# A change to a kernel

A Trainium2 kernel in raw Bass. Each change is traced through the code before it is run; then its result is given, and at the end why.

## The inputs

From the reference program:

~~~python
kernel_name = 'mk_seq_postln_d2_jaxref_r8_47fc44'
~~~

The reference program's inputs, by name, type and shape:

~~~text
L0_attn_hidden_states: float32 [4, 256, 256]
L0_attn_Wq: float32 [3072, 256]
L0_attn_Wk: float32 [3072, 256]
L0_attn_Wv: float32 [2048, 256]
L0_attn_Wo: float32 [256, 2048]
L0_ffn_W1: float32 [1024, 256]
L0_ffn_W2: float32 [256, 1024]
L0_ffn_W3: float32 [1024, 256]
L1_attn_norm1_w: float32 [256]
L1_attn_wq: float32 [256, 128]
L1_attn_wk: float32 [256, 128]
L1_attn_wv: float32 [256, 256]
L1_attn_w_ig: float32 [256, 8]
L1_attn_b_ig: float32 [8]
L1_attn_w_fg: float32 [256, 8]
L1_attn_b_fg: float32 [8]
L1_attn_w_og: float32 [256, 256]
L1_attn_mh_w: float32 [256]
L1_attn_w_out: float32 [256, 256]
L1_attn_norm2_w: float32 [256]
L1_attn_w_gate: float32 [256, 1024]
L1_attn_w_up: float32 [256, 1024]
L1_attn_w_down: float32 [1024, 256]
L1_ffn_w_gate: int8 [256, 1024]
L1_ffn_w_up: int8 [256, 1024]
L1_ffn_w_down: int8 [1024, 256]
L1_ffn_s_gate: float32 [1024]
L1_ffn_s_up: float32 [1024]
L1_ffn_s_down: float32 [256]
~~~

## The kernel

This version passes the check below. Parts that the changes do not touch are left out, as marked.

~~~python
import math
import numpy as np
import concourse.bass as bass
from concourse import mybir
from contextlib import ExitStack
F32 = mybir.dt.float32
F32R = mybir.dt.float32r
I8 = mybir.dt.int8
ACT = mybir.ActivationFunctionType
ALU = mybir.AluOpType
AX = mybir.AxisListType
P = 128
# ... lines 13 to 20 left out
PIECE = 512
# ... lines 22 to 27 left out
def attention(nc, keep, x_tok, x_T, w_att, w_ffn0, w2_raw, rope, ident_d, had_d):
# ... lines 29 to 32 left out
    for name in ("TB", "X"):
        keep[name] = both.enter_context(nc.psum_tensor(name, [P, 2 * S], F32))
    for name in ("out_ready", "acc_done"):
        keep[name] = both.enter_context(nc.semaphore(name))
    with ExitStack() as ctx:
# ... lines 38 to 72 left out
        SC = [pb("SC0", [P, TT, S]), keep["TB"][:, :].rearrange("p (t n) -> p t n", t=TT)]
# ... lines 74 to 77 left out
        LAST_OUT = (keep["X"], keep["TB"])
# ... lines 79 to 129 left out
        for step in (1, 2, 4):
            for i in range(FT):
                if not i & step:
                    a, b = place[i], place[i + step]
                    butterflies += [(spare, a, b, ALU.add), (b, a, b, ALU.subtract)]
# ... lines 135 to 159 left out
        def _(sp):
            def spill(s, k, i):
                scr, spilled = ((scr_q, spill_q), (scr_k, spill_k))[i]
                for part, src, done in ((0, rot_h, rope_hi), (1, rot_l, rope_lo)):
                    sp.wait_ge(done, 2 * s + i + 1)
                    for half in range(2):
                        sp.dma_start(scr[k % 2, 2 * part + half].rearrange("p j n -> j p n"),
                                     src[:, i, half, :].bitcast(F32)).then_inc(spilled, 16)
            def fill(s, k):
# ... lines 169 to 178 left out
                for dst, r in ((K2, 0), (K3, 2)):
                    for half in range(2):
                        sp.dma_start(dst[64 * half:64 * half + 64, par, :, :].bitcast(F32),
# ... lines 182 to 241 left out
        def _(pe):
# ... lines 243 to 298 left out
            def scores(s, k, j):
# ... lines 300 to 308 left out
                for t in range(TT):
# ... lines 310 to 317 left out
                    else:
                        r = slice(32 * j, 32 * j + 32)
                        for half in range(2):
                            qh, ql = Q2[r, 0, half, q], Q2[r, 0, 2 + half, q]
                            kh, kl = K2[r, 0, half, :], K2[r, 0, 2 + half, :]
                            pe.matmul(out, qh, kh, start=False, stop=False)
                            pe.matmul(out, qh, kl, start=False, stop=False)
                            last = pe.matmul(out, ql, kh, start=False, stop=(half == 1))
# ... lines 326 to 413 left out
            for _ in range(WARM):
# ... lines 415 to 464 left out
        def _(act):
# ... lines 466 to 565 left out
        def _(dve):
            def part(s, k, p):
                if p < 2:
# ... lines 569 to 574 left out
                    for f in range(2):
                        table = tables[:, p, f:f + 1, :].broadcast_to([P, 2, S])
# ... lines 577 to 599 left out
            def accumulate(s, k):
# ... lines 601 to 606 left out
                dve.tensor_tensor(xres[:, rows, :], OUT[:, :, :], xres[:, rows, :], ALU.add).then_inc(acc_done, 1)
# ... lines 608 to 690 left out
        def _(pool):
            def rotate(s, k, p):
# ... lines 693 to 697 left out
                pool.tensor_tensor(y[:, S:2 * S], c[:, S:2 * S], sn[:, 0:S], ALU.add).then_inc(rope_sum, 1)
# ... lines 699 to 771 left out
            for c in range(B - 2):
                pool.wait_ge(ln_aggr, TT * (c + 1))
                pool.tensor_scalar(vare[:, c, :], mv[:, c, :, 1], LN_EPS, None, ALU.add).then_inc(ln_var, 1)
# ... lines 775 to 785 left out
HM, DQ, DH = 8, 16, 32
CAP = 15.0
RMS_EPS = 1e-6
BIG = 1e30
LP = 5
C_N1, C_MH, C_N2, C_SG, C_SU, C_LO, C_SIGN = 0, 2, 4, 6, 14, 22, 23
N_COLS = 24
PAIR = 64 + DH + 1
WIDE = 96 + P
def layers(nc, keep, wl_d, wg_d, bg_d, cols_d, mask_d, wm_d, w8_d, sdown_d, out_d):
    xTh, xTl, WBh, WBl, xres, ident, stage, QKh, QKl = (
        keep[k] for k in ("xTh", "xTl", "WBh", "WBl", "xres", "ident", "stage", "QKh", "QKl"))
    with keep["both"], ExitStack() as ctx:
        def sb(name, shape, dt=F32):
            return ctx.enter_context(nc.sbuf_tensor(name, shape, dt))
        def pb(name, shape=(P, 512)):
            return ctx.enter_context(nc.psum_tensor(name, list(shape), F32))
        def sem(name):
            return ctx.enter_context(nc.semaphore(name))
        def halves(a):
            return [a[:, i, :, :].rearrange("p a (b d) -> p (a b) d", b=2) for i in range(2)]
        (WDh, fh), (WDl, fl) = halves(QKh), halves(QKl)
        WLh, WLl = sb("WLh", [P, LP, PIECE], F32R), sb("WLl", [P, LP, PIECE], F32R)
        WI = sb("WI", [P, 12, PIECE], F32R)
        gate_w = WI[:, :, :].rearrange("p a n -> p (a n)")[:, 12 * PIECE - 4 * KT * WIDE:]
        WGh, WGl = (gate_w[:, i * 2 * KT * WIDE:(i + 1) * 2 * KT * WIDE].rearrange("p (t g n) -> p t g n", t=KT, g=2)
                    for i in range(2))
        raw = sb("raw2", [P, RING, PIECE])
        raw8_words = raw[:, 0:3, :].rearrange("p a n -> p (a n)").bitcast(mybir.dt.int32)
        raw8 = raw8_words.bitcast(I8).rearrange("p (a n) -> p a n", n=PIECE)
        x1 = sb("x1", [P, B * TT, D])
        cols = sb("cols", [P, N_COLS])
        bg = sb("bg", [P, 2])
        bgs = sb("bgs", [P, 2])
        mask = sb("mask", [P, P])
        sdown = sb("sdown", [P, D])
        stats = sb("stats", [P, TT, 6])
        mv = sb("mv", [P, TT, 2])
        vare = sb("vare", [P, TT])
        rstd = sb("rstd", [P, TT])
        ssq = sb("ssq", [P, TT])
        mse = sb("mse", [P, TT])
        rrms = sb("rrms", [P, TT])
        mhalf = sb("mhalf", [P, TT * HM])
        xs = sb("xs", [P, TT, D])
        ga, gb = sb("ga", [P, 2, 384]), sb("gb", [P, 2, 384])
        q_hi = fh[:, 4:6, :].rearrange("p a d -> p (a d)")
        hTh, hTl = (a[:, 0, :].rearrange("p (t n) -> p t n", t=KT) for a in (WLh, WLl))
        V1 = sb("V1", [P, B, TT, HM, DH + 1])
        gt = sb("gt", [P, 2, S])
        rows = sb("rows", [P, 6 * S])
        cumS, gr, nm, ones, M = (rows[:, i * S:(i + 1) * S] for i in range(5))
        gcol = sb("gcol", [P, TT, P])
        enm = sb("enm", [P, TT, P])
        nn, n2, msq, hv, hsc = (sb(n, [P, TT * HM]) for n in ("nn", "n2", "msq", "hv", "hsc"))
        hraw = sb("hraw", [P, TT, HM * (DH + 1)])
        ho = sb("ho", [P, TT, D])
        stage1 = sb("stage1", [P, HM * 384])
        wg_f = stage1[:, 0:2 * KT * WIDE].rearrange("p (t g n) -> p t g n", t=KT, g=2)
        A = [a[:, :].rearrange("p (h n) -> p h n", h=HM) for a in (stage, stage1)]
        decay_buf = [ga[:, 0, :], ga[:, 1, :], rows[:, 768:1152], rows[:, 1152:1536]]
        weight_buf = [gb[:, 0, :], gb[:, 1, :], rows[:, 0:384], rows[:, 384:768]]
        og_v = x1[:, :, :].rearrange("p (c t) d -> p c t d", c=B)
        scr_m = nc.dram_tensor("scr_m", (B, 32, S + P), F32).ap()
        UG = [pb(f"UG{i}") for i in range(4)]
        OUTS = pb("OUTS", (P, 2, 512))
        TB, X = keep["TB"], keep["X"]
        names = """wl_in wg_in small_in consts_set wg_hi wg_split wl_hi wl_split int8_in int8_done wm_hi wm_split
            ln_stats ln_aggr ln_var rstd_ready x_new ssq_ready ms_ready rms_ready xs_ready xs_copied
            xt_ready xt_hi xt_split x_added scaled stored
            bgs_ready qk_ready qk_hi qk_split vog_ready v_taken og_ready gates_ready gates_tanh sp_ready
            chain_step m_ready nm_ready m_out masked_rows rows_ready gcol_ready enm_ready
            st_ready e_ready c_ready pv_ready vt_ready back_ready taken abs_ready nn_ready n2_ready n2_squared sq_ready msq_ready hv_ready
            hsc_ready hs_ready ho_ready hoT_ready hoT_hi hoT_split wo_ready x1_ready x1_mid""".split()
        s_ = {n: sem("l_" + n) for n in names}
        a_first = [sem(f"l_a_first{i}") for i in range(2)]
        a_half = [[sem(f"l_a_half{i}_{j}") for j in range(2)] for i in range(2)]
        quarter_in = a_half[0] + a_first
        wm_in = [sem(f"l_wm_in{i}") for i in range(RING)]
        ffn_sems = [{n: sem(f"f{i}_{n}") for n in ("up", "silu", "gated", "f_hi", "f_lo", "down")} for i in range(3)]
        xh_v = xTh[:, :, :].rearrange("p t (c n) -> p t c n", c=B)
        xl_v = xTl[:, :, :].rearrange("p t (c n) -> p t c n", c=B)
        res_v = xres[:, :, :].rearrange("p (c t) d -> p c t d", c=B)
        x1_v = x1[:, :, :].rearrange("p (c t) d -> p c t d", c=B)
        def settle(eng, *values):
            for v in values:
                if not isinstance(v, int):
                    eng.compute_val(v)
            eng.wait_ge(s_["small_in"], 16 * 4)
            return values
        def dve_stats(dve, k, c):
            l = N_LN[k] + c
            if k:
                added, = settle(dve, N_ADD[k] + c + 1)
                dve.wait_ge(s_["x_added"], added)
            for t in range(TT):
                dve.bn_stats(stats[:, t, :], res_v[:, c, t, :]).then_inc(s_["ln_stats"], 1)
            done, = settle(dve, 2 * l + 2) if k else (2 * l + 2,)
            dve.wait_ge(s_["ln_stats"], done)
            for t in range(TT):
                dve.bn_aggr(mv[:, t, :], stats[:, t, :]).then_inc(s_["ln_aggr"], 1)
        def pool_ln(pool, k, c):
            l = N_LN[k] + c
            done, = settle(pool, 2 * l + 2) if k else (2 * l + 2,)
            pool.wait_ge(s_["ln_aggr"], done)
            pool.tensor_scalar(vare[:, :], mv[:, :, 1], LN_EPS, None, ALU.add).then_inc(s_["ln_var"], 1)
            pool.wait_ge(s_["ln_var"], l + 1)
            pool.tensor_tensor(rstd[:, :], vare[:, :], mhalf[:, 0:TT], ALU.pow).then_inc(s_["rstd_ready"], 1)
        def dve_apply(dve, k, c):
            l = N_LN[k] + c
            dve.wait_ge(s_["rstd_ready"], l + 1)
            for t in range(TT):
                last = dve.tensor_scalar(res_v[:, c, t, :], res_v[:, c, t, :], mv[:, t, 0:1], rstd[:, t:t + 1],
                                         ALU.subtract, ALU.mult)
            last.then_inc(s_["x_new"], 1)
            if k == 3:
                read, new = settle(dve, N_T[3] + c, l + 1)
                dve.wait_ge(s_["xt_ready"], read)
                dve.wait_ge(s_["x_new"], new)
                dve.tensor_copy(xs[:, :, :], res_v[:, c, :, :]).then_inc(s_["xs_copied"], 1)
        def rms_src(k):
            return res_v if k == 1 else x1_v
        def act_ssq(act, k, c):
            x_done, read = settle(act, (N_LN[1] if k == 1 else 0) + c + 1, N_T[k] + c)
            act.wait_ge(s_["x_new" if k == 1 else "x1_ready"], x_done)
            act.wait_ge(s_["xt_ready"], read)
            for t in range(TT):
                last = act.activation(xs[:, t, :], rms_src(k)[:, c, t, :], ACT.Square, accum_out=ssq[:, t:t + 1])
            last.then_inc(s_["ssq_ready"], 1)
        def pool_rms(pool, k, c):
            m = N_RMS[k] + c
            done, = settle(pool, m + 1)
            pool.wait_ge(s_["ssq_ready"], done)
            pool.tensor_scalar(mse[:, :], ssq[:, :], 1.0 / D, RMS_EPS, ALU.mult, ALU.add).then_inc(s_["ms_ready"], 1)
            pool.wait_ge(s_["ms_ready"], m + 1)
            pool.tensor_tensor(rrms[:, :], mse[:, :], mhalf[:, 0:TT], ALU.pow).then_inc(s_["rms_ready"], 1)
        def dve_xs(dve, k, c):
            m = N_RMS[k] + c
            dve.wait_ge(s_["rms_ready"], m + 1)
            for t in range(TT):
                last = dve.tensor_scalar(xs[:, t, :], rms_src(k)[:, c, t, :], rrms[:, t:t + 1], None, ALU.mult)
            last.then_inc(s_["xs_ready"], 1)
        def pe_T(pe, k, c):
# ... lines 929 to 937 left out
            for f in range(KT):
                for t in range(TT):
                    src = xs[:, t, f * P:(f + 1) * P] if k else res_v[:, c, t, f * P:(f + 1) * P]
                    last = pe.transpose(TB[:, f * S + t * P:f * S + (t + 1) * P], src, ident[:, :])
            last.then_inc(s_["xt_ready"], 1)
        W_COL = {1: C_N1, 2: C_N2}
        def act_hi(act, k, c):
# ... lines 945 to 947 left out
            tb = TB[:, :].rearrange("p (t n) -> p t n", t=KT)
# ... lines 949 to 955 left out
        def dve_lo(dve, k, c):
            n = N_T[k] + c
            dve.wait_ge(s_["xt_hi"], n + 1)
            tb = TB[:, :].rearrange("p (t n) -> p t n", t=KT)
# ... lines 960 to 972 left out
        def w_up(kind, t, ht, which, hi=True):
# ... lines 974 to 976 left out
        def w_down(kind, ht, hi=True):
# ... lines 978 to 1088 left out
        def add_out(dve, kind, c):
# ... lines 1090 to 1094 left out
            if kind == 2:
                dve.wait_ge(s_["x_added"], N_ADD[4] + c)
                dve.wait_ge(s_["xt_ready"], N_T[3] + B)
                dve.tensor_tensor(xs[:, :, :], src, sdown[:, :].rearrange("p (a d) -> p a d", a=1).broadcast_to([P, TT, D]),
# ... lines 1099 to 1101 left out
            dve.tensor_tensor(res_v[:, c, :, :], src, res_v[:, c, :, :], ALU.add).then_inc(s_["x_added"], 1)
# ... lines 1103 to 1126 left out
        PAIRS = HM // 2
        def stack(c, i):
            return WI[:, 3 * c + i, :]
        heads_v = OUTS[:, :, :].rearrange("p t (h n) -> p t h n", h=HM)[:, :, :, 0:DH + 1]
        gate_sums = (X[:, 0:S], OUTS[:, 1, 0:S])
        hraw_v = hraw[:, :, :].rearrange("p t (h n) -> p t h n", h=HM)
# ... lines 1133 to 1168 left out
        def _(sp):
            sp.dma_start(cols[:, :], cols_d).then_inc(s_["small_in"], 16)
            sp.dma_start(bg[:, :], bg_d).then_inc(s_["small_in"], 16)
            sp.dma_start(mask[:, :], mask_d).then_inc(s_["small_in"], 16)
            sp.dma_start(sdown[:, :], sdown_d.broadcast_to([P, D])).then_inc(s_["small_in"], 16)
# ... lines 1174 to 1178 left out
            def m_first(quarter):
                at = slice(2 * quarter, 2 * quarter + 2)
                sp.dma_start(A[0][:, at, :], scr_m[0:1, at, :].broadcast_to([P, 2, S + P])).then_inc(quarter_in[quarter], 16)
            def m_rows(c, half):
                at = slice(4 * half, 4 * half + 4)
                if c > 1:
                    sp.wait_ge(s_["e_ready"], HM * (c - 2) + 4 * half + 4)
                sp.dma_start(A[c % 2][:, at, :], scr_m[c:c + 1, at, :].broadcast_to([P, 4, S + P])).then_inc(a_half[c % 2][half], 16)
# ... lines 1187 to 1192 left out
            sp.wait_ge(s_["m_ready"], 1)
            out_rows = scr_m.rearrange("c h n -> (c h) n")
            sp.dma_start(out_rows[:, 0:S], M[:, :]).then_inc(s_["m_out"], 16)
            sp.dma_start(out_rows[:, S:S + P], M[:, P:S]).then_inc(s_["m_out"], 16)
            sp.wait_ge(s_["m_out"], 32)
            for quarter in range(4):
                m_first(quarter)
            for c in range(1, B):
                for half in range(2):
                    m_rows(c, half)
# ... lines 1203 to 1209 left out
        def _(pe):
# ... lines 1211 to 1231 left out
            def project_qk(c):
                if c == 0:
                    pe.wait_ge(s_["wl_split"], LP - 1)
                for i in range(2):
                    if c:
                        pe.wait_ge(s_["qk_split"], 2 * c - 1 + i)
                    for n in range(2):
                        w = slice((2 * i + n) * P, (2 * i + n + 1) * P)
                        last = six(UG[i][:, n * S:(n + 1) * S], [(WLh[:, t, w], WLl[:, t, w]) for t in range(KT)],
                                   x_parts(c))
                    last.then_inc(s_["qk_ready"], 1)
            def project_vog(c):
                for t in range(TT):
                    if c:
                        pe.wait_ge(s_["og_ready"], 2 * (c - 1) + t + 1)
                    rows = slice(t * P, (t + 1) * P)
                    six(UG[2 + t][:, :], [(xh_v[:, f, c, rows], xl_v[:, f, c, rows]) for f in range(KT)],
                        [(WLh[:, 2 + f, :], WLl[:, 2 + f, :]) for f in range(KT)]).then_inc(s_["vog_ready"], 1)
            def project(c):
                project_qk(c)
                project_vog(c)
            def rows_T():
                pe.wait_ge(s_["nm_ready"], 1)
                for i, row in enumerate((gr, nm)):
                    for t in range(TT):
                        at = (2 * i + t) * P
                        last = pe.transpose(X[:, at:at + P], row[:, t * P:(t + 1) * P], ident[:, :])
                last.then_inc(s_["rows_ready"], 1)
            def scores(c, h):
                r, n = slice(32 * (h % 4), 32 * (h % 4) + 32), (h // 4) * S
                if h == 0:
                    pe.wait_ge(s_["qk_split"], 2 * B if c == 0 else 2 * (c + 1))
                if c or h >= 2:
                    pe.wait_ge(s_["c_ready"], HM * c + h - 1)
                bank = UG[h % 2]
                for keys, q, out in ((n, slice(n, n + S), bank[:, 0:S]), (n + P, slice(n + P, n + S), bank[:, S:S + P])):
                    pe.matmul(out, stack(c, 1)[r, keys:keys + P], stack(c, 0)[r, q], start=True, stop=False)
                    last = pe.matmul(out, stack(c, 2)[r, keys:keys + P], stack(c, 0)[r, q], start=False, stop=True)
                last.then_inc(s_["st_ready"], 1)
            def values(c, pair):
                two = (2 * pair, 2 * pair + 1)
                pe.wait_ge(s_["c_ready"], HM * c + 2 * pair + 2)
                if c == 0 and pair == 0:
                    pe.wait_ge(s_["og_ready"], TT * B)
                if c or pair >= 2:
                    pe.wait_ge(s_["vt_ready"], HM // 2 * c + pair - 1)
                w = [weight_buf[(HM * c + h) % 4] for h in two]
                out = [UG[2 + pair % 2][i * 64:i * 64 + DH + 1, 0:S] for i in range(2)]
                for i, h in enumerate(two):
                    pe.matmul(out[i][:, 0:P], V1[:, c, 0, h, :], w[i][:, 0:P], start=True, stop=True)
                for i, h in enumerate(two):
                    pe.matmul(out[i][:, P:S], V1[:, c, 0, h, :], w[i][:, P:S], start=True, stop=False)
                for i, h in enumerate(two):
                    pe.matmul(out[i][:, P:S], V1[:, c, 1, h, :], w[i][:, S:S + P], start=False,
                              stop=True).then_inc(s_["pv_ready"], 1)
            def back(c, pair):
                pe.wait_ge(s_["vt_ready"], HM // 2 * c + pair + 1)
                if c and pair == 0:
                    pe.wait_ge(s_["taken"], c)
                for t in range(TT):
                    last = pe.transpose(OUTS[:, t, pair * P:pair * P + PAIR], gt[0:PAIR, pair % 2, t * P:(t + 1) * P],
                                        ident[0:PAIR, 0:PAIR])
                last.then_inc(s_["back_ready"], 1)
            def heads_T(c):
                pe.wait_ge(s_["ho_ready"], c + 1)
                if c:
                    pe.wait_ge(s_["x1_ready"], c)
                else:
                    pe.wait_ge(s_["enm_ready"], 1)
                for f in range(KT):
                    for t in range(TT):
                        last = pe.transpose(X[:, f * S + t * P:f * S + (t + 1) * P], ho[:, t, f * P:(f + 1) * P],
                                            ident[:, :])
                last.then_inc(s_["hoT_ready"], 1)
            def project_out(c):
                pe.wait_ge(s_["hoT_split"], c + 1)
                if c == 0:
                    pe.wait_ge(s_["wl_split"], LP)
                for t in range(TT):
                    rows = slice(t * P, (t + 1) * P)
                    last = six(X[:, t * D:(t + 1) * D], [(hTh[:, f, rows], hTl[:, f, rows]) for f in range(KT)],
                               [(WLh[:, 4, f * D:(f + 1) * D], WLl[:, 4, f * D:(f + 1) * D]) for f in range(KT)])
                last.then_inc(s_["wo_ready"], 1)
            def heads(c):
                if c == 0:
                    scores(0, 0)
                    scores(0, 1)
                for pair in range(PAIRS):
                    if pair + 1 < PAIRS:
                        scores(c, 2 * pair + 2)
                        scores(c, 2 * pair + 3)
                    elif c + 1 < B:
                        scores(c + 1, 0)
                        scores(c + 1, 1)
                    if pair == 2 and c >= 2:
                        project_out(c - 2)
                    values(c, pair)
                    if pair:
                        back(c, pair - 1)
                    elif c:
                        back(c - 1, PAIRS - 1)
                    if pair == 0 and c >= 2:
                        heads_T(c - 2)
                    if pair == 1 and c >= 3:
                        pe_T(pe, 2, c - 3)
            project(0)
            for c in range(B - 2):
                project_gates(c)
            pe_T(pe, 1, B - 1)
            project_gates(B - 2)
            project_qk(1)
            project_gates(B - 1)
            project_vog(1)
            project(2)
            rows_T()
            project(3)
            for c in range(B):
                heads(c)
            def finish_heads(k, c, ht):
                if ht == 0:
                    back(3, PAIRS - 1)
                    heads_T(2)
                if ht == 1:
                    pe_T(pe, 2, 1)
                if ht == 2:
                    project_out(2)
                if ht == 5:
                    heads_T(3)
                if ht == 6:
                    pe_T(pe, 2, 2)
                if ht == 7:
                    project_out(3)
            def finish_last(ht):
                if ht == 2:
                    pe_T(pe, 2, 3)
            ffn_pe(pe, 1, finish_heads, finish_last)
            def turn_last(ht):
                if ht == 0:
                    pe_T(pe, 3, 3)
            ffn_pe(pe, 2, None, turn_last)
        @block.scalar
        def _(act):
            ffn_act(act, 0)
            act.wait_ge(s_["wg_in"], 16)
            act.activation(WGh, wg_f, ACT.Copy).then_inc(s_["wg_hi"], 1)
            act.wait_ge(s_["small_in"], 16 * 4)
            act.activation(nn[:, 0:1], cols[:, C_LO:C_LO + 1], ACT.Exp)
            def evac_q(c):
                act.wait_ge(s_["qk_ready"], 2 * c + 1)
                if c:
                    act.wait_ge(s_["qk_split"], 2 * c - 1)
                act.activation(q_hi, UG[0][:, :], ACT.Copy).then_inc(s_["qk_hi"], 1)
            def evac_k(c):
                act.wait_ge(s_["qk_ready"], 2 * c + 2)
                act.activation(stack(c, 1), UG[1][:, :], ACT.Copy,
                               scale=cols[:, C_SIGN:C_SIGN + 1]).then_inc(s_["qk_hi"], 1)
            def evac_og(c):
                for t in range(TT):
                    act.wait_ge(s_["v_taken"], 2 * c + t + 1)
                    act.activation(og_v[:, c, t, :], UG[2 + t][:, D:2 * D], ACT.Tanh, scale=0.5).then_inc(s_["og_ready"], 1)
            def gates():
                act.wait_ge(s_["gates_ready"], B)
                act.wait_ge(s_["bgs_ready"], 1)
                for n in range(2):
                    last = act.activation(gt[:, n, :], gate_sums[n], ACT.Tanh, scale=1.0 / CAP,
                                          bias=bgs[:, n:n + 1])
                last.then_inc(s_["gates_tanh"], 1)
                act.wait_ge(s_["gates_tanh"], 1)
                act.activation(gt[:, 1, :], gt[:, 1, :], ACT.Exp, scale=-CAP).then_inc(s_["gates_tanh"], 1)
                act.wait_ge(s_["gates_tanh"], 2)
                act.activation(gt[:, 1, :], gt[:, 1, :], ACT.Ln, bias=1.0).then_inc(s_["sp_ready"], 1)
            def exp_nm():
                act.wait_ge(s_["gcol_ready"], 1)
                act.activation(enm[:, :, :], X[:, S:2 * S].rearrange("p (t h) -> p t h", t=TT),
                               ACT.Exp).then_inc(s_["enm_ready"], 1)
            def decay(c, h):
                if h % 2 == 0:
                    act.wait_ge(s_["masked_rows"], HM // 2 * c + h // 2 + 1)
                if c or h >= 4:
                    act.wait_ge(s_["c_ready"], HM * c + h - 3)
                e, a, at = decay_buf[(HM * c + h) % 4], A[c % 2], 32 * c + h
                act.activation(e[:, 0:S], a[:, h, 0:S], ACT.Exp, scale=-1.0, bias=gcol[:, 0, at:at + 1])
                act.activation(e[:, S:S + P], a[:, h, S:S + P], ACT.Exp, scale=-1.0,
                               bias=gcol[:, 1, at:at + 1]).then_inc(s_["e_ready"], 1)
            def take_pair(c, pair):
                act.wait_ge(s_["pv_ready"], HM * c + 2 * pair + 2)
                if c or pair >= 2:
                    act.wait_ge(s_["back_ready"], HM // 2 * c + pair - 1)
                act.activation(gt[0:PAIR, pair % 2, :], UG[2 + pair % 2][0:PAIR, 0:S], ACT.Copy).then_inc(s_["vt_ready"], 1)
            def take(c):
                act.wait_ge(s_["back_ready"], HM // 2 * (c + 1))
                if c:
                    act.wait_ge(s_["ho_ready"], c)
                act.activation(hraw_v, heads_v, ACT.Copy).then_inc(s_["taken"], 1)
            def squares(c):
                act.wait_ge(s_["taken"], c + 1)
                if c:
                    act.wait_ge(s_["hoT_ready"], c)
                for t in range(TT):
                    last = act.activation(ho[:, t, :].rearrange("p (h n) -> p h n", h=HM),
                                          hraw_v[:, t, :, 0:DH], ACT.Square, scale=math.sqrt(4.0 / DH))
                last.then_inc(s_["sq_ready"], 1)
            def hoT(c):
                act.wait_ge(s_["hoT_ready"], c + 1)
                if c:
                    act.wait_ge(s_["wo_ready"], c)
                for f in range(KT):
                    last = act.activation(hTh[:, f, :], X[:, f * S:(f + 1) * S], ACT.Copy,
                                          scale=cols[:, C_MH + f:C_MH + f + 1])
                last.then_inc(s_["hoT_hi"], 1)
            def mlp_hi(lo_, hi_):
                for i in range(lo_, hi_):
                    act.wait_ge(wm_in[i % RING], 16 * (i // RING + 1))
                    if i == 0:
                        act.wait_ge(ffn_sems[0]["down"], FT * B)
                    act.activation(mlp_place(i, True), raw[:, i % RING, :], ACT.Copy).then_inc(s_["wm_hi"], 1)
            mlp_hi(0, 5)
            act_ssq(act, 1, 3)
            evac_q(0)
            evac_k(0)
            evac_og(0)
            act_hi(act, 1, 3)
            mlp_hi(5, 6)
            evac_q(1)
            mlp_hi(6, 7)
            evac_k(1)
            mlp_hi(7, 8)
            gates()
            evac_og(1)
            mlp_hi(8, 9)
            evac_q(2)
            mlp_hi(9, 10)
            evac_k(2)
            mlp_hi(10, 12)
            evac_og(2)
            exp_nm()
            evac_q(3)
            evac_k(3)
            decay(0, 0)
            decay(0, 1)
            evac_og(3)
            decay(0, 2)
            decay(0, 3)
            for c in range(B):
                for pair in range(PAIRS):
                    if pair:
                        take_pair(c, pair - 1)
# ... lines 1479 to 1484 left out
                    for u in (HM * c + 2 * pair + 4, HM * c + 2 * pair + 5):
                        if u < HM * B:
                            decay(u // HM, u % HM)
# ... lines 1488 to 1518 left out
        def _(dve):
            dve.wait_ge(keep["out_ready"], SLOTS)
            for t, bank in enumerate((X, TB)):
                dve.tensor_tensor(res_v[:, B - 1, t, :], bank[:, 0:D], res_v[:, B - 1, t, :], ALU.add)\
# ... lines 1523 to 1533 left out
            def chain():
                dve.wait_ge(s_["sp_ready"], 1)
                dve.wait_ge(s_["consts_set"], 3)
                dve.tensor_tensor_scan(cumS[:, :], ones[:, :], gt[:, 1, :], 0.0, ALU.mult, ALU.add).then_inc(s_["chain_step"], 1)
                dve.wait_ge(s_["chain_step"], 1)
                dve.scalar_tensor_tensor(gr[:, :], gt[:, 0, :], CAP, cumS[:, :], ALU.mult, ALU.add).then_inc(s_["chain_step"], 1)
                dve.wait_ge(s_["chain_step"], 2)
                dve.tensor_tensor_scan(M[:, :], ones[:, :], gr[:, :], -BIG, ALU.mult, ALU.max).then_inc(s_["m_ready"], 1)
                dve.wait_ge(s_["m_ready"], 1)
                dve.tensor_tensor(nm[:, :], cumS[:, :], M[:, :], ALU.subtract).then_inc(s_["nm_ready"], 1)
# ... lines 1544 to 1551 left out
            def take_v(c, t):
                dve.wait_ge(s_["vog_ready"], 2 * c + t + 1)
                dve.tensor_copy(V1[:, c, t, :, 0:DH], UG[2 + t][:, 0:D].rearrange("p (h n) -> p h n", h=HM))\
# ... lines 1555 to 1560 left out
            def mask_rows(c, quarter):
                if c == 0:
                    dve.wait_ge(quarter_in[quarter], 16)
                else:
                    dve.wait_ge(a_half[c % 2][quarter // 2], 16 if c == 1 else 32)
                a = A[c % 2][:, 2 * quarter:2 * quarter + 2, :].rearrange("p h (b n) -> p h b n", n=P)[:, :, 0:3:2, :]
                m = mask[:, :].rearrange("p (a b n) -> p a b n", a=1, b=1).broadcast_to([P, 2, 2, P])
                dve.tensor_tensor(a, a, m, ALU.add).then_inc(s_["masked_rows"], 1)
            def weigh(c, h):
                dve.wait_ge(s_["st_ready"], HM * c + h + 1)
                dve.wait_ge(s_["e_ready"], HM * c + h + 1)
                u = HM * c + h
                if u >= 4:
                    dve.wait_ge(s_["pv_ready"], u - 3)
                dve.scalar_tensor_tensor(weight_buf[u % 4], UG[h % 2][:, 0:384], 1.0 / math.sqrt(DQ), decay_buf[u % 4],
                                         ALU.mult, ALU.mult).then_inc(s_["c_ready"], 1)
            def head_sums(c):
                dve.wait_ge(s_["taken"], c + 1)
                if c == 0:
                    dve.wait_ge(s_["enm_ready"], 1)
                if c:
                    dve.wait_ge(s_["n2_ready"], c)
                nn_v, sums = nn[:, :].rearrange("p (t h) -> p t h", t=TT), hraw_v[:, :, :, DH]
                dve.scalar_tensor_tensor(nn_v, sums, -1.0, enm[:, :, 32 * c:32 * c + HM], ALU.mult,
                                         ALU.max).then_inc(s_["abs_ready"], 1)
                dve.wait_ge(s_["abs_ready"], c + 1)
                dve.scalar_tensor_tensor(nn_v, sums, 1.0, nn_v, ALU.mult, ALU.max).then_inc(s_["nn_ready"], 1)
                dve.wait_ge(s_["sq_ready"], c + 1)
                if c:
                    dve.wait_ge(s_["hv_ready"], c)
                dve.tensor_reduce(msq[:, :].rearrange("p (t h) -> p t h", t=TT),
                                  ho[:, :, :].rearrange("p t (h n) -> p t h n", h=HM), axis=AX.X,
                                  op=ALU.add).then_inc(s_["msq_ready"], 1)
            def norm_b(c):
                dve.wait_ge(s_["hsc_ready"], c + 1)
                for t in range(TT):
                    sc = hsc[:, t * HM:(t + 1) * HM].rearrange("p (h n) -> p h n", n=1).broadcast_to([P, HM, DH])
                    last = dve.tensor_tensor(ho[:, t, :].rearrange("p (h n) -> p h n", h=HM), hraw_v[:, t, :, 0:DH], sc,
                                             ALU.mult)
                last.then_inc(s_["hs_ready"], 1)
                dve.wait_ge(s_["hs_ready"], c + 1)
                dve.wait_ge(s_["og_ready"], 2 * c + 2)
                dve.scalar_tensor_tensor(ho[:, :, :], og_v[:, c, :, :], 1.0, ho[:, :, :], ALU.add,
                                         ALU.mult).then_inc(s_["ho_ready"], 1)
            def hoT(c):
                dve.wait_ge(s_["hoT_hi"], c + 1)
                for f in range(KT):
                    last = dve.scalar_tensor_tensor(hTl[:, f, :], X[:, f * S:(f + 1) * S], cols[:, C_MH + f:C_MH + f + 1],
                                                    hTh[:, f, :].bitcast(F32), ALU.mult, ALU.subtract)
                last.then_inc(s_["hoT_split"], 1)
            def add_heads(c):
                dve.wait_ge(s_["wo_ready"], c + 1)
                dve.tensor_tensor(x1_v[:, c, :, :], X[:, :].rearrange("p (t d) -> p t d", t=TT), res_v[:, c, :, :],
                                  ALU.add).then_inc(s_["x1_ready"], 1)
                dve.wait_ge(s_["x1_ready"], c + 1)
                dve.tensor_tensor(res_v[:, c, :, :], x1_v[:, c, :, :], res_v[:, c, :, :], ALU.add).then_inc(s_["x1_mid"], 1)
            add_out(dve, 0, 3)
            dve_stats(dve, 1, 3)
            dve_apply(dve, 1, 3)
            dve_xs(dve, 1, 3)
            split(0)
            dve_lo(dve, 1, 3)
            split(1)
            chain()
            split(2)
            dve.wait_ge(s_["rows_ready"], 1)
            dve.tensor_copy(gcol[:, :, :], X[:, 0:S].rearrange("p (t h) -> p t h", t=TT)).then_inc(s_["gcol_ready"], 1)
            split_q(3)
            mask_rows(0, 0)
            split_k(3)
            mask_rows(0, 1)
            take_v(3, 0)
            take_v(3, 1)
            for c in range(B):
                for pair in range(PAIRS):
                    weigh(c, 2 * pair)
                    weigh(c, 2 * pair + 1)
                    if c == 0 and pair == 0:
                        mask_rows(0, 2)
                        mask_rows(0, 3)
                    if c == 0 and pair in (1, 2):
                        mask_rows(1, 2 * pair - 2)
                        mask_rows(1, 2 * pair - 1)
                    if c in (1, 2) and pair < 2:
                        mask_rows(c + 1, 2 * pair)
                        mask_rows(c + 1, 2 * pair + 1)
                    if pair == 0 and c >= 2:
                        norm_b(c - 2)
                    if pair == 1 and c >= 3:
                        dve_xs(dve, 2, c - 3)
                    if pair == 2 and c >= 2:
                        hoT(c - 2)
                    if pair == 2 and c:
                        head_sums(c - 1)
                    if pair == 3 and c >= 3:
                        dve_lo(dve, 2, c - 3)
                    if pair == 3 and c >= 2:
                        add_heads(c - 2)
            def finish_heads(k, c, ht):
                if ht == 0:
                    hoT(2)
                if ht == 1:
                    head_sums(3)
                if ht == 2:
                    dve_lo(dve, 2, 1)
                if ht == 3:
                    add_heads(2)
                if ht == 4:
                    norm_b(3)
                if ht == 5:
                    dve_xs(dve, 2, 2)
                if ht == 6:
                    hoT(3)
                if ht == 7:
                    dve_lo(dve, 2, 2)
                    add_heads(3)
            def finish_last(ht):
                if ht == 1:
                    dve_xs(dve, 2, 3)
                if ht == 3:
                    dve_lo(dve, 2, 3)
            norm_b(2)
            dve_xs(dve, 2, 1)
            ffn_dve(dve, 1, finish_heads, finish_last)
            def split_last(ht):
                if ht == 1:
                    dve_lo(dve, 3, 3)
            ffn_dve(dve, 2, None, split_last)
            add_out(dve, 2, 3)
            dve_stats(dve, 4, 3)
            dve_apply(dve, 4, 3)
        @block.gpsimd
        def _(pool):
            pool.wait_ge(s_["consts_set"], 3)
            def int8_pieces(c):
                pool.wait_ge(s_["st_ready"], HM * B)
                pool.wait_ge(s_["int8_in"], 16)
                for i in range(4):
                    pool.tensor_copy(WI[:, (c - 1) * 4 + i, :], raw8[:, (c - 1) * 4 + i, :]).then_inc(s_["int8_done"], 1)
            pool_ln(pool, 0, B - 2)
            pool_ln(pool, 0, B - 1)
            pool.wait_ge(s_["wl_in"], 16)
            def split_wl(i):
                pool.tensor_copy(WLh[:, i, :], raw[:, i, :]).then_inc(s_["wl_hi"], 1)
                pool.wait_ge(s_["wl_hi"], i + 1)
                pool.tensor_tensor(WLl[:, i, :], raw[:, i, :], WLh[:, i, :].bitcast(F32), ALU.subtract).then_inc(s_["wl_split"], 1)
            for i in range(LP - 1):
                split_wl(i)
            ffn_pool(pool, 0)
            split_wl(LP - 1)
            def head_scales(c):
                pool.wait_ge(s_["nn_ready"], c + 1)
                pool.tensor_scalar(n2[:, :], nn[:, :], 2.0 * math.sqrt(RMS_EPS), None, ALU.mult).then_inc(s_["n2_ready"], 1)
                pool.wait_ge(s_["n2_ready"], c + 1)
                if c:
                    pool.wait_ge(s_["hsc_ready"], c)
                pool.tensor_tensor(hv[:, :], n2[:, :], n2[:, :], ALU.mult).then_inc(s_["n2_squared"], 1)
                pool.wait_ge(s_["n2_squared"], c + 1)
                pool.wait_ge(s_["msq_ready"], c + 1)
                pool.tensor_tensor(hv[:, :], msq[:, :], hv[:, :], ALU.add).then_inc(s_["hv_ready"], 1)
                pool.wait_ge(s_["hv_ready"], c + 1)
                if c:
                    pool.wait_ge(s_["hs_ready"], c)
                pool.tensor_tensor(hsc[:, :], hv[:, :], mhalf[:, :], ALU.pow).then_inc(s_["hsc_ready"], 1)
            def split_mlp(lo_, hi_):
                for i in range(lo_, hi_):
                    pool.wait_ge(s_["wm_hi"], i + 1)
                    pool.tensor_tensor(mlp_place(i, False), raw[:, i % RING, :], mlp_place(i, True).bitcast(F32),
                                       ALU.subtract).then_inc(s_["wm_split"], 1)
            pool_ln(pool, 1, 3)
            pool_rms(pool, 1, 3)
            pool.wait_ge(s_["xs_ready"], N_RMS[1] + 4)
            split_mlp(0, 12)
            head_scales(0)
            head_scales(1)
            pool_rms(pool, 2, 0)
            head_scales(2)
            pool_rms(pool, 2, 1)
            head_scales(3)
            pool_rms(pool, 2, 2)
            ffn_pool(pool, 1, int8_pieces)
            ffn_pool(pool, 2)
            pool_ln(pool, 4, 3)
def _layout(i):
    f = np.float32
    x = i["L0_attn_hidden_states"].reshape(TOK, D)
    def by_kt(m):
        return m.reshape(-1, P, m.shape[1]).transpose(1, 0, 2)
    Wq, Wk, Wv, Wo = (i["L0_attn_" + n] for n in ("Wq", "Wk", "Wv", "Wo"))
    w_att = np.empty((NG, P, GP, PIECE), f)
    for g in range(NG):
        rot = [W[H * DN:].reshape(H, 2, DR // 2, D)[HG * g:HG * g + HG, half].reshape(P, D)
               for W in (Wq, Wk) for half in range(2)]
        w_att[g, :, 0:2] = by_kt(np.concatenate(rot).T)
        for pair in range(2):
            h = HG * g + 2 * pair
            w_att[g, :, 2 + 2 * pair:4 + 2 * pair] = by_kt(
                np.concatenate([W[n * DN:(n + 1) * DN] for n in (h, h + 1) for W in (Wq, Wk)]).T)
        w_att[g, :, 6:8] = by_kt(Wv[g * PIECE:(g + 1) * PIECE].T)
        w_att[g, :, 8:10] = Wo[:, g * PIECE:(g + 1) * PIECE].T.reshape(2, 2, P, D).transpose(2, 0, 1, 3).reshape(P, 2, PIECE)
    def gate_up(gate, up):
        both = np.stack([gate.reshape(D, FT, P), up.reshape(D, FT, P)], 2)
        return both.reshape(KT, P, 4, PIECE).transpose(1, 0, 2, 3).reshape(P, 8, PIECE)
    def down(m):
        return by_kt(m).reshape(P, 4, PIECE)
    def heads(m):
        return np.repeat(m.reshape(D, HM, 1, DQ), 2, 2).reshape(D, 2 * P)
    def pad(a, before, n):
        return np.concatenate([np.zeros(a.shape[:-1] + (before,), f), a,
                               np.zeros(a.shape[:-1] + (n - before - a.shape[-1],), f)], -1)
    L1 = {n[8:]: v for n, v in i.items() if n.startswith("L1_attn_")}
    F1 = {n[7:]: v for n, v in i.items() if n.startswith("L1_ffn_")}
    wl = np.empty((P, LP, PIECE), f)
    wl[:, 0:2] = by_kt(np.concatenate([heads(L1["wq"]), heads(L1["wk"])], 1))
    wl[:, 2:4] = by_kt(np.concatenate([L1["wv"], L1["w_og"]], 1))
    wl[:, 4] = by_kt(L1["w_out"]).reshape(P, PIECE)
    t = np.arange(S, dtype=f)[:, None]
    inv = (f(1.0) / f(10000.0) ** (np.arange(0, DR, 2, dtype=f) / f(DR))).astype(f)
    angle = (t * inv).astype(f)
    tab = np.tile(np.stack([np.cos(angle).T, np.sin(angle).T]), (1, HG, 1)).transpose(1, 0, 2)
    rope = np.stack([tab * f(math.sqrt(DN / DR)), tab], 1).astype(f)
    lower = (np.arange(P)[:, None] % 32 >= DQ).astype(f)
    had = np.ones((1, 1), f)
    while len(had) < P:
        had = np.block([[had, had], [had, -had]])
    return {
        "x_tok": x, "x_T": x.T, "w_att": w_att,
        "w_ffn0": gate_up(i["L0_ffn_W1"].T, i["L0_ffn_W3"].T), "w2_raw": down(i["L0_ffn_W2"].T),
        "rope": rope, "ident_d": np.eye(P, dtype=f), "had_d": had * f(1 / math.sqrt(FF)),
        "wl_d": wl, "wg_d": by_kt(np.concatenate([pad(L1["w_ig"], 96, WIDE), pad(L1["w_fg"], 96, WIDE)], 1)).reshape(P, -1),
        "bg_d": np.tile(pad(np.stack([L1["b_ig"], L1["b_fg"]]), 0, 32).T, (B, 1)),
        "cols_d": np.concatenate([v.reshape(-1, P).T for v in (L1["norm1_w"], L1["mh_w"], L1["norm2_w"], F1["s_gate"], F1["s_up"])]
                                 + [lower, 2 * lower - 1], 1),
        "mask_d": np.tril(np.full((P, P), BIG, f), -1),
        "wm_d": np.concatenate([gate_up(L1["w_gate"], L1["w_up"]), down(L1["w_down"])], 1),
        "w8_d": np.ascontiguousarray(
            np.concatenate([gate_up(F1["w_gate"], F1["w_up"]), down(F1["w_down"])], 1).reshape(P, 12 * PIECE)).view(np.int32),
        "sdown_d": F1["s_down"].reshape(1, D),
    }
def build(nc, out_d, x_tok, x_T, w_att, w_ffn0, w2_raw, rope, ident_d, had_d, **later):
    with ExitStack() as ctx:
        def sb(name, shape, dt):
            return ctx.enter_context(nc.sbuf_tensor(name, shape, dt))
        keep = {
# ... lines 1805 to 1808 left out
            "stage": sb("stage", [P, HM * 384], F32),
# ... lines 1810 to 1823 left out
~~~

## The check

Each version is built for the chip and then run in the instruction-level simulator with its race detector on. The run must end, and the outputs must be finite and agree with the reference within bounds. A version can fail by a data race, a semaphore race, a deadlock, NaN or inf, wrong values, a read of memory that it has not written, or a refusal by the build. The simulator fills memory that was never written with NaN and refuses most reads of bytes that still belong to an earlier tile.

## Change 1, to the kernel above

~~~diff
--- before.py
+++ after.py
@@ -854,7 +854,7 @@
             ln_stats ln_aggr ln_var rstd_ready x_new ssq_ready ms_ready rms_ready xs_ready xs_copied
             xt_ready xt_hi xt_split x_added scaled stored
             bgs_ready qk_ready qk_hi qk_split vog_ready v_taken og_ready gates_ready gates_tanh sp_ready
-            chain_step m_ready nm_ready m_out masked_rows rows_ready gcol_ready enm_ready
+            chain_step m_ready nm_ready m_out masked masked_rows rows_ready gcol_ready enm_ready
             st_ready e_ready c_ready pv_ready vt_ready back_ready taken abs_ready nn_ready n2_ready n2_squared sq_ready msq_ready hv_ready
             hsc_ready hs_ready ho_ready hoT_ready hoT_hi hoT_split wo_ready x1_ready x1_mid""".split()
         s_ = {n: sem("l_" + n) for n in names}
@@ -1405,8 +1405,10 @@
                 act.activation(enm[:, :, :], X[:, S:2 * S].rearrange("p (t h) -> p t h", t=TT),
                                ACT.Exp).then_inc(s_["enm_ready"], 1)
             def decay(c, h):
-                if h % 2 == 0:
-                    act.wait_ge(s_["masked_rows"], HM // 2 * c + h // 2 + 1)
+                if c == 0 and h % 2 == 0:
+                    act.wait_ge(s_["masked_rows"], h // 2 + 1)
+                if c and h % 4 == 0:
+                    act.wait_ge(s_["masked"], 32 * (2 * (c - 1) + h // 4 + 1))
                 if c or h >= 4:
                     act.wait_ge(s_["c_ready"], HM * c + h - 3)
                 e, a, at = decay_buf[(HM * c + h) % 4], A[c % 2], 32 * c + h
@@ -1638,12 +1640,6 @@
                     if c == 0 and pair == 0:
                         mask_rows(0, 2)
                         mask_rows(0, 3)
-                    if c == 0 and pair in (1, 2):
-                        mask_rows(1, 2 * pair - 2)
-                        mask_rows(1, 2 * pair - 1)
-                    if c in (1, 2) and pair < 2:
-                        mask_rows(c + 1, 2 * pair)
-                        mask_rows(c + 1, 2 * pair + 1)
                     if pair == 0 and c >= 2:
                         norm_b(c - 2)
                     if pair == 1 and c >= 3:
@@ -1731,7 +1727,17 @@
             pool_rms(pool, 1, 3)
             pool.wait_ge(s_["xs_ready"], N_RMS[1] + 4)
             split_mlp(0, 12)
+            def add_mask(c):
+                for half in range(2):
+                    pool.wait_ge(a_half[c % 2][half], 16 if c == 1 else 32)
+                    a = A[c % 2][:, 4 * half:4 * half + 4, :].rearrange("p h (b n) -> p h b n", n=P)
+                    for b in (0, 2):
+                        m = mask[:, :].rearrange("p (a n) -> p a n", a=1).broadcast_to([P, 4, P])
+                        pool.dma_start(a[:, :, b, :], m, accum_op=ALU.add).then_inc(s_["masked"], 16)
+            add_mask(1)
+            add_mask(2)
             head_scales(0)
+            add_mask(3)
             head_scales(1)
             pool_rms(pool, 2, 0)
             head_scales(2)
~~~

### Trace

1. The diff, hunk by hunk.
 - Names list: adds one semaphore, `masked`.
 - `decay`: for c = 0 it waits `masked_rows` on even h. For c >= 1 it waits `masked` at h = 0 and h = 4.
 - DVE loop: removes `mask_rows(1..3, quarter)`. `mask_rows(0, ·)` stays.
 - Pool stream: adds `add_mask(c)`, accumulating DMAs from `mask` into `A[c % 2]` blocks 0 and 2, each adding 16 to `masked`. `add_mask(1)` and `add_mask(2)` come before `head_scales(0)`, and `add_mask(3)` after it.

2. Operands of the new DMA. `A[c % 2][:, 4*half:4*half+4, :]` is [128, 4, 384] fp32, split as b = 3, n = 128. `a[:, :, b, :]` is [128, 4, 128] with dim 0 the partitions and 512-byte contiguous runs. The source is `mask` with a zero step over the 4 heads, also [128, 4, 128]. Both sides are fp32 in SBUF, and a source may repeat. The Trainium skill's page on DMA bandwidth and descriptors ties accumulation to SWDGE, which means GpSimd, and `pool.dma_start` is that. Per partition there are four runs, so the descriptor count is small. The operands close as legal.

3. Arithmetic. The removed operation added `mask` to `[:, :, 0:3:2, :]`, which is blocks 0 and 2. The new loop `for b in (0, 2)` adds the same values once each, and the two destinations are disjoint. Two halves of four heads cover all eight heads. No value fault arises if the order holds.

4. Is `mask` loaded before Pool reads it? SP loads it with `small_in` += 16 as one of four loads. Pool runs `pool_ln(pool, 1, 3)` before `add_mask`; with k = 1 this calls `settle`, which runs `eng.wait_ge(s_["small_in"], 16 * 4)`. All four loads count to 64, so the wait needs every one of them. Closed.

5. Is the row data in `A` before the accumulate? c = 1: `a_half[1][half] >= 16`, one load each from `m_rows(1, half)`. c = 2: `a_half[0][half] >= 32`. `quarter_in = a_half[0] + a_first`, so quarters 0 and 1 of c = 0 gave 16 to each `a_half[0]`, and `m_rows(2, half)` gives the second 16. That load waits `e_ready` 4 or 8, and decay(0, ·) comes after the DVE masks that waited for the first load. c = 3: 32 on `a_half[1]`, the second load being behind `e_ready` 12 or 16. The loads close.

6. Does Pool stall in a cycle? `add_mask(2)` needs `e_ready` 8, so decay(0, 7), which needs `c_ready` 4 and no `masked`. `add_mask(1)` is already issued. `head_scales(0)` needs `nn_ready` and `msq_ready` from `head_sums(0)` at DVE c = 1, pair 2. Reaching that point needs decays up to u = 13, which wait `masked` 32 and 64 from `add_mask(1)`. It also needs weigh and `take` work of c = 0.
 Decay(2, 0) is u = 16, issued at ACT c = 1, pair 2, and needs `masked` 96, whose DMAs come from `add_mask(2)` before `head_scales(0)`. `add_mask(3)` needs `e_ready` 16, so decay(1, 7), which is u = 15 and needs `c_ready` 12. Decay(3, 0) is u = 24 at ACT c = 2, pair 2, and needs 160. From Pool, DVE `norm_b(0)` at c = 2, pair 0 needs only `head_scales(0)`, which precedes `add_mask(3)`. No cycle is visible in the printed lines; some ACT lines are left out.

7. Thresholds of `masked`. Each half issues two DMAs, worth 32. The waits are 32*(2*(c-1) + h//4 + 1):
 - c = 1: 32, 64.
 - c = 2: 96, 128.
 - c = 3: 160, 192.
 Twelve DMAs give 192 in total, so the last wait can be met. The sum is right if increments arrive strictly in issue order.

8. Do they arrive in that order? Take c = 1. Pool runs `wait_ge(a_half[1][0], 16)`, issues D0 (heads 0–3, b = 0) and D1 (heads 0–3, b = 2), runs `wait_ge(a_half[1][1], 16)`, then issues D2 and D3 (heads 4–7). The SP loads of both halves were issued back to back, long before Pool leaves `split_mlp(0, 12)`, so the second wait can be met at once. Nothing waits on `masked` between D1 and D2.
 All four can be in flight with one semaphore that can reach 64, while ACT waits for 32. The same DMA page says that each of the 16 SDMA engines posts its own +1 independently, that completion is not in issue order, and that two DMAs in flight on one semaphore can fill each other's count. With D0 at 14, D1 at 10, D2 at 6 and D3 at 2, the value is 32, yet neither D0 nor D1 has landed.

9. Does any other line close it? The ACT wait for c = 1, h = 0 is only `masked >= 32` plus `c_ready` 5, a count from c = 0 weighing. Then `act.activation(e[:, 0:S], a[:, h, 0:S], ...)` reads heads that D0 writes, and the next activation reads block 2 that D1 writes. Neither carries any wait on those DMAs besides that count. All four being on one Pool queue does not order completion. The removed form had DVE increments on `masked_rows`, where the operation itself fired each one.

10. Middle and last trips. c = 2: the half-0 pair may overlap the half-1 pair. `m_rows(2, 1)` is gated by `e_ready` 8, but both may have landed before Pool arrives, so the wait for 96 has the same ambiguity with up to 128 possible. c = 3: the wait for 160 against up to 192 is likewise ambiguous; 192 itself is exact. The waits for 64 and 128 are probably settled: `add_mask(2)` may be issued before `add_mask(1)` has drained, since Pool needs only `a_half[0]`, so 64 is not protected by any wait on `masked` either.

11. Correction to step 10: "probably settled" is too strong for 64. Pool can issue the DMAs of `add_mask(2)` once c = 0 decays are done, while D0–D3 are outstanding, so 64 too can be met by a mix.

12. The c = 0 path. `masked_rows` now receives four increments and `decay(0, h)` waits 1 to 4. `mask_rows(0, 0)` to `(0, 3)` remain in the DVE stream, the last two after weigh(0, 1), and decay(0, 4) waits for 3. This closes.

13. Weighing. Operands, sources, totals and progress hold. The fault is that the intermediate thresholds of `masked` can be met by increments of different DMAs in flight together. The first is the wait for 32 at decay(1, 0). The unordered read of `A[1]` against D0 and D1 is its consequence, so the semaphore fault is met first. The forecast is a semaphore race on `masked`, with a data race on `A` as the nearest alternative.

Verdict before the run: it fails with a semaphore race (chance of passing: 8 in 100).

### Result

The version failed with a semaphore race.

~~~text
SemaphoreRace: Activation (I-6793) waits for semaphore $200 l_masked >= 32, which can be met by Pool (I-8367) (incremented it to 16), Pool (I-8368) (incremented it to 32) and also by Pool (I-8373) (incremented it to 80), Pool (I-8374) (incremented it to 96): on hardware the wait may pass after either.
~~~

## Trying a fix

Step 8 found it. I-8367 and I-8368 (16, 32) are the half-0 pair of `add_mask(1)`; by count, I-8373 and I-8374 (80, 96) are that of `add_mask(2)`, as step 11 feared. Pool must await each pair before issuing the next, which also mends 64 to 160.

~~~diff
--- before.py
+++ after.py
@@ -1735,4 +1735,5 @@
                         m = mask[:, :].rearrange("p (a n) -> p a n", a=1).broadcast_to([P, 4, P])
                         pool.dma_start(a[:, :, b, :], m, accum_op=ALU.add).then_inc(s_["masked"], 16)
+                    pool.wait_ge(s_["masked"], 32 * (2 * (c - 1) + half + 1))
             add_mask(1)
             add_mask(2)
~~~

Each pair now ends at exactly 32, 64, up to 192 before Pool issues another, so every later increment is ordered after those a wait on `masked` counts. Pool waits only for DMAs already issued, so no cycle arises, and no semaphore is added. What remains is a second fault hidden by the first, such as a left-out line that relied on `masked_rows` passing 4, or a hazard of the accumulating DMA. Neither shows in the printed lines. Chance of passing: 86 in 100.

The patched version stopped with an error in the simulator.

~~~text
RuntimeError: Attempt to update semaphore #157 f2_down but uncleared and last updated by x_new
~~~

### A second try, on top of the first

The race on `masked` is no longer reported: the first patch closed it, and a fault that it hid now shows. Semaphore #157, as `f2_down`, is updated while still uncleared from `x_new`. In `layers` that name would be `l_x_new`, so the bare name likely belongs to left-out lines of `attention`. `f2_down` is the last semaphore that `layers` takes: `names`, `a_first`, `a_half`, `wm_in`, then `ffn_sems` with `down` last. Change 1 added `masked`, one more, so the last request likely fell on a used number. The total must drop by one. `n2_squared` can go: it and `n2_ready` are both raised once per c by Pool in `head_scales`. On one semaphore, n2 is written at 2c + 1 and squared at 2c + 2, and the DVE wait for trip c - 1's write becomes 2c - 1.

~~~diff
--- before.py
+++ after.py
@@ -856,5 +856,5 @@
             bgs_ready qk_ready qk_hi qk_split vog_ready v_taken og_ready gates_ready gates_tanh sp_ready
             chain_step m_ready nm_ready m_out masked masked_rows rows_ready gcol_ready enm_ready
-            st_ready e_ready c_ready pv_ready vt_ready back_ready taken abs_ready nn_ready n2_ready n2_squared sq_ready msq_ready hv_ready
+            st_ready e_ready c_ready pv_ready vt_ready back_ready taken abs_ready nn_ready n2_ready sq_ready msq_ready hv_ready
             hsc_ready hs_ready ho_ready hoT_ready hoT_hi hoT_split wo_ready x1_ready x1_mid""".split()
         s_ = {n: sem("l_" + n) for n in names}
@@ -1582,5 +1582,5 @@
                     dve.wait_ge(s_["enm_ready"], 1)
                 if c:
-                    dve.wait_ge(s_["n2_ready"], c)
+                    dve.wait_ge(s_["n2_ready"], 2 * c - 1)
                 nn_v, sums = nn[:, :].rearrange("p (t h) -> p t h", t=TT), hraw_v[:, :, :, DH]
                 dve.scalar_tensor_tensor(nn_v, sums, -1.0, enm[:, :, 32 * c:32 * c + HM], ALU.mult,
@@ -1708,9 +1708,9 @@
                 pool.wait_ge(s_["nn_ready"], c + 1)
                 pool.tensor_scalar(n2[:, :], nn[:, :], 2.0 * math.sqrt(RMS_EPS), None, ALU.mult).then_inc(s_["n2_ready"], 1)
-                pool.wait_ge(s_["n2_ready"], c + 1)
+                pool.wait_ge(s_["n2_ready"], 2 * c + 1)
                 if c:
                     pool.wait_ge(s_["hsc_ready"], c)
-                pool.tensor_tensor(hv[:, :], n2[:, :], n2[:, :], ALU.mult).then_inc(s_["n2_squared"], 1)
-                pool.wait_ge(s_["n2_squared"], c + 1)
+                pool.tensor_tensor(hv[:, :], n2[:, :], n2[:, :], ALU.mult).then_inc(s_["n2_ready"], 1)
+                pool.wait_ge(s_["n2_ready"], 2 * c + 2)
                 pool.wait_ge(s_["msq_ready"], c + 1)
                 pool.tensor_tensor(hv[:, :], msq[:, :], hv[:, :], ALU.add).then_inc(s_["hv_ready"], 1)
~~~

The total returns to that of the passing kernel, so `f2_down` should again get the number it had there. Pool waits for each `n2_ready` increment before making the next, so the odd and even counts stay exact, and the DVE wait is met where it was before. The masks kept their closed order in the last run. The remaining risks are a left-out use of `n2_squared`, another rule behind the semaphore numbers, and a fault in what runs after the stop. Chance of passing: 88 in 100.

The patched version passed the check.

The passing run, not made on a chip, confirms both patches together; the second was not tested alone. The pair waits cure the race but give up overlap between mask DMAs, and the one for 192 orders nothing later. "Pool must await each pair" is too strong: a semaphore per parity and half could also separate the counts, though that takes four semaphores, when one more already led to the second error. That `f2_down` is the last semaphore taken, and why #157 was reused, are guesses at left-out lines that the pass fits, and "must drop by one" rests on them.

## Why change 1 failed

The deciding rule is in the DMA page of the Trainium skill: a DMA's 16 engines each post a +1 independently, so DMAs in flight on one semaphore fill each other's count, and queue order does not give completion order. A later increment is safe if it is ordered after the wait or after the increments that the wait counted. Here it was after neither, because Pool waited on `a_half` and never on `masked`. Before the change, DVE `tensor_tensor` operations in one in-order queue raised `masked_rows` on completion.

A chip would be harmed too, since `Exp` could read rows without the mask; not run.

The second fault has its own rule: a semaphore that is taken over from earlier code which left it raised must be cleared before it is updated under a new name. Adding one semaphore likely moved the last one taken onto such a number; merging `n2_squared` into `n2_ready` restores the old total.

The trace in hindsight. The forecast was right, and step 8 decided it.

Step 8 is too narrow in "one semaphore that can reach 64", which counts only D0 to D3: all eight DMAs of `add_mask(1)` and `add_mask(2)` can precede the wait, since `decay(0, 7)` comes before `decay(1, 0)` and gives `e_ready` 8, so the bound is 128. Its claim that the loads were issued "long before Pool leaves `split_mlp(0, 12)`" is not shown: SP issues them only after `m_ready`, and no printed line orders that before the end of `split_mlp`. The race does not need it, since both waits on `a_half[1]` can be met before ACT reaches `decay(1, 0)`. Step 10's "up to 128" for the wait for 96 may be too low as well: `decay(1, 7)` precedes `decay(2, 0)`, so `add_mask(3)` could also be in flight if `take(0)` and `squares(0)` stand before it, and their place is left out. Step 10's "probably settled" for 64 is false and was corrected in step 11. For 128 it is false too, and step 11 left it standing: `decay(2, 2)` waits for `c_ready` 15, which DVE gives only after `head_sums(0)`, and `decay(1, 7)` gives `e_ready` 16, so `head_scales(0)` can be done and the DMAs of `add_mask(3)` can be in flight before the wait for 128 at `decay(2, 4)`.

The first result settles only the wait for 32; the later thresholds were never run without the added waits. Step 6 rested partly on left-out Activation lines, and the passing run bears out that no cycle arises. The data race on `A` that steps 9 and 13 name has the same cause, and the patched version lacks it. Step 1 noted that the list gains a semaphore, but no step asked what that does to the numbers of those taken after it; that fault showed only once the race was gone.

To carry over. When compute work that signalled one step at a time becomes several DMAs on one shared semaphore, check for every intermediate threshold whether any later DMA, including those of the next round, can be issued before that wait has passed without being ordered after the DMAs that the wait counts. Count the semaphores too: one more can push a later one onto a number that is not cleared.
